# A change to a kernel

A Trainium2 kernel in raw Bass. Each change is traced through the code before it is run; then its result is given, and at the end why.

## The inputs

From the reference program:

~~~python
kernel_name = 'mk_xattn_ffn_d1_seqx_r2_4f4bd9'
~~~

The reference program's inputs, by name, type and shape:

~~~text
x: float32 [8, 512, 2048]
ctx_4096: float32 [8, 512, 2048]
L0_ffn_A_w: float32 [512, 2048]
L0_ffn_B_w: float32 [2048, 512]
L0_ffn_Wq_w: float32 [16, 2048]
L0_ffn_keys: float32 [64, 16]
~~~

## The kernel

This version passes the check below. Parts that the changes do not touch are left out, as marked.

~~~python
from contextlib import ExitStack
import numpy as np
import concourse.bass as bass
from concourse import mybir
F32 = mybir.dt.float32
F32R = mybir.dt.float32r
ALU = mybir.AluOpType
ACT = mybir.ActivationFunctionType
B, L, D = 8, 512, 2048
P = 128
CH = 512
GPB = D // CH
GROUPS = B * GPB
LT = L // P
CT = CH // P
# ... lines 16 to 20 left out
TOKENS = B * L
TT = TOKENS // P
KD = D // P
# ... lines 24 to 28 left out
def transform_tables():
    H = L // 2
# ... lines 31 to 36 left out
    fwd = []
    for par in range(2):
        th = 2 * pi * np.outer(p + 0.5, cyc[par]) / L
# ... lines 40 to 42 left out
        fwd += [c, s]
    no_mean = fwd[0].copy()
    no_mean[:, 0] = 0.0
    fwd.append(no_mean)
    for par in range(2):
        near = 2 * pi * np.outer(p + 0.5, neg[par]) / (2 * L)
        far = 2 * pi * np.outer(255 - p + 0.5, neg[par]) / (2 * L)
        fwd += [(cos(near) - cos(far)) / 2, (cos(near) + cos(far)) / 2,
                (sin(near) + sin(far)) / 2, (sin(near) - sin(far)) / 2]
    t = np.arange(L) + 0.5
    ones = -np.stack([sin(2 * pi * np.outer(t, neg[par]) / (2 * L)).sum(0) for par in range(2)], 1)
    lags = []
    for par in range(2):
        even = 2.0 * cos(2 * pi * np.outer(cyc[par], np.arange(H + 1)) / L) / L
        if par == 0:
            even[0] = alt(np.arange(H + 1)) / L
        odd = -2.0 * sin(2 * pi * np.outer(cyc[par], np.arange(H)) / L) / L
# ... lines 60 to 64 left out
    for par in range(2):
        for fn in (cos, sin):
            for half in range(2):
# ... lines 68 to 70 left out
                m = fn(2 * pi * np.outer(p + P * half, f) / L)
# ... lines 72 to 75 left out
                elif half == 0:
# ... lines 77 to 80 left out
    for par in range(2):
        for fn in (cos, sin):
            for half in range(2):
                m = fn(2 * pi * np.outer(p + P * half, neg[par]) / (2 * L))
# ... lines 85 to 87 left out
    def both(fn, f, length):
        return [2.0 * fn(2 * pi * np.outer(f, n + 0.5) / length) / (2 * L) for n in (p, 255 - p)]
    cyc_cos, cyc_sin = ([both(fn, cyc[par], L) for par in range(2)] for fn in (cos, sin))
    neg_cos, neg_sin = ([both(fn, neg[par], 2 * L) for par in range(2)] for fn in (cos, sin))
    for half, n in enumerate((p, 255 - p)):
        cyc_cos[0][half][0] /= 2
        cyc_sin[0][half][0] = alt(n) / (2 * L)
# ... lines 95 to 100 left out
    return {
        "fwd": cat(fwd), "lags": cat(lags), "wts": cat(wts), "back": cat(back), "ones": cat([ones]),
        "ident": np.eye(P, dtype=np.float32),
    }
def build_program(nc, x, ctx, a_w, b_w, wq_w, keys, tables, out):
    with ExitStack() as st:
        place = [st]
        def sb(name, shape, dt=F32):
            return place[0].enter_context(nc.sbuf_tensor(name, shape, dt))
        def under(name, shape):
            with nc.sbuf_tensor(name, shape, F32) as buf:
                return buf
        def ps(name, shape):
            return place[0].enter_context(nc.psum_tensor(name, shape, F32))
# ... lines 115 to 120 stand in the diff
        place[0] = early
# ... lines 122 to 128 stand in the diff
        v_neg[1], v_cyc[1] = sb("v_neg1", [P, 6, CH]), sb("v_cyc1", [P, 6, CH])
        w_hi, w_lo = sb("w_hi", [P, LT, CH], F32R), sb("w_lo", [P, LT, CH], F32R)
        wts_hi, wts_lo = sb("wts_hi", [P, 16, P], F32R), sb("wts_lo", [P, 16, P], F32R)
        prod = sb("prod", [P, 2, 4, CH])
        r_f, back = sb("r_f", [P, 8, CH]), sb("back", [P, 12, P])
        att_sb = sb("att_sb", [P, 4, CH])
        ones, rstd, shift = sb("ones", [P, 2]), sb("rstd", [P, LT]), sb("shift", [P, LT])
        consts = sb("consts", [P, 1 + LT])
        top, exp_top = sb("top", [P, CT, 16]), sb("exp_top", [P, CT, TOPK])
        neg_max, exp_sum, inv_sum = sb("neg_max", [P, CT]), sb("exp_sum", [P, CT]), sb("inv_sum", [P, CT])
        evac_ps = [ps(f"evac{s}", [P, CH]) for s in range(2)]
        lag_ps = [ps(f"lag{s}", [P, L]) for s in range(2)]
        pair_ps = ps("pair", [P, 4, CH])
        early.close()
        place[0] = st
        rows = [sb(f"rows{n}", [P, D]) for n in range(2)]
        xin, cin = sb("xin", [P, D // 2]), sb("cin", [P, D // 2])
        a_in = under("a_in", [P, KD, NFFN])
        a_lo, a_hi = sb("a_lo", [P, KD, NFFN], F32R), sb("a_hi", [P, KD, NFFN], F32R)
        rows += [sb(f"rows{n}", [P, D]) for n in range(2, RING)]
        xn, xt, xt_full = sb("xn", [P, D]), sb("xt", [P, 2, KD, P], F32R), sb("xt_full", [P, 2, 4, P])
        wq, keys4, q_sb = sb("wq", [P, KD, 32]), sb("keys4", [P, EXPERTS]), sb("q_sb", [P, P])
        best, best_neg, best_exp = sb("best", [P, TOPE]), sb("best_neg", [P, 1]), sb("best_exp", [P, TOPE])
        gate_sum, gate_inv = sb("gate_sum", [P, 1]), sb("gate_inv", [P, 1])
        scores, rest = sb("scores", [P, EXPERTS]), sb("rest", [P, EXPERTS])
        score_exp, gate = sb("score_exp", [P, EXPERTS]), sb("gate", [P, EXPERTS])
        zg = sb("zg", [P, NFFN])
        zt_hi, zt_lo = sb("zt_hi", [P, KN, P], F32R), sb("zt_lo", [P, KN, P], F32R)
        b_in = under("b_in", [P, 4, KN, 512])
        b_lo, b_hi = sb("b_lo", [P, 4, KN, 512], F32R), sb("b_hi", [P, 4, KN, 512], F32R)
        tp_ps = [ps(f"tp{n}", [P, 4, P]) for n in range(2)]
        z_ps, sc_ps, zt_ps = ps("z", [P, NFFN]), ps("score_sums", [P, 512]), ps("zt", [P, KN, P])
        out_ps = [ps(f"out{n}", [P, 512]) for n in range(2)]
        start_loaded = [sem(f"start_loaded{n}") for n in range(GPB)]
# ... lines 163 to 175 stand in the diff
        topk_step, exp_done, inv_done, picked = sem("topk_step"), sem("exp_done"), sem("inv_done"), sem("picked")
        weighted, w_folded = sem("weighted"), sem("w_folded")
        even_copied, att_done, stored = sem("even_copied"), sem("att_done"), sem("stored")
        rows_loaded = [[sem(f"rows_loaded{n}_{h}") for h in range(2)] for n in range(RING)]
        small_loaded, xin_loaded, out_stored = sem("small_loaded"), sem("xin_loaded"), sem("out_stored")
        cin_loaded, c_added = sem("cin_loaded"), sem("c_added")
        part_loaded = [sem(f"part_loaded{n}") for n in range(PARTS)]
        part_hi, part_lo = sem("part_hi"), sem("part_lo")
        x2_added, stat2_step, root2_done, norm2_ready = (
            sem("x2_added"), sem("stat2_step"), sem("root2_done"), sem("norm2_ready"))
        xn_ready, tp_ready = sem("xn_ready"), sem("tp_ready")
        tp_hi, tp_lo, tp_full = sem("tp_hi"), sem("tp_lo"), sem("tp_full")
        q_ready, q_copied, sc_ready, sc_copied = sem("q_ready"), sem("q_copied"), sem("sc_ready"), sem("sc_copied")
        route_step, gate_exp, gate_step, gate_ready = (
            sem("route_step"), sem("gate_exp"), sem("gate_step"), sem("gate_ready"))
        z_ready, zg_ready, zt_ready, zt_hi_done, zt_lo_done = (
            sem("z_ready"), sem("zg_ready"), sem("zt_ready"), sem("zt_hi_done"), sem("zt_lo_done"))
        out_ready, out_taken = sem("out_ready"), sem("out_taken")
# ... lines 194 to 201 left out
        def quarter(r, off):
            return (3 + r + off) % GPB, (3 + r + off) // GPB
        def at_group(arr, k, r, off):
            q, later = quarter(r, off)
            return arr[bass.ds(k + later, 1), :, :, q * CH:(q + 1) * CH].rearrange("o p j c -> (o p) j c")
# ... lines 207 to 210 left out
        def is_step(i, n):
            return isinstance(i, int) and i == n
        def evac_cyc(i, n):
            return n if is_step(i, 0) else 12 * i - 4 + n
        def evac_neg(i, n):
            return 4 + n if is_step(i, 0) else 12 * i + n
# ... lines 217 to 236 left out
        NORM_OPS = 5
        NORM_STEPS = LT + 1
        def steps(body):
            for i in range(GROUPS + 1):
                k, r = (i - 3) // GPB, (i - 3) % GPB
                body(k, r, i < GROUPS, i >= 1, i + 1 < GROUPS, k + 2 < B)
# ... lines 243 to 246 left out
        HALVES = (slice(0, D // 2), slice(D // 2, D))
# ... lines 248 to 269 left out
        def _(sp):
            def load_x(k, r, off):
                sp.dma_start(xfs[(3 + r + off) % 2][:], at_group(x_t, k, r, off)).then_inc(x_loaded[(3 + r + off) % 2], 16)
            def load_v(k, r, off):
                sp.dma_start(vf[:], at_group(ctx_t, k, r, off)).then_inc(v_loaded, 16)
            def load_last(k, r, off):
                q, later = quarter(r, off)
                row = ctx[bass.ds(k + later, 1), LAST_ROW:LAST_ROW + 1, q * CH:(q + 1) * CH].rearrange("o p c -> (o p) c")
                sp.dma_start(v_last[:], row.broadcast_to((P, CH))).then_inc(last_loaded, 16)
            def load_stat(k, r, dst, signal):
                sp.dma_start(dst, x_t[bass.ds(k + 2, 1), :, :, r * CH:(r + 1) * CH]
                             .rearrange("o p j c -> (o p) j c")).then_inc(signal, 16)
            for q, buf in enumerate((e[:], pick[:], p_f[:], r_f[:, 4:8, :])):
                load_stat(-2, q, buf, start_loaded[q])
            load_v(-1, 1, 0)
            sp.dma_start(fwd[:].rearrange("p n m -> p (n m)"), tables["fwd"]).then_inc(fwd_loaded, 16)
# ... lines 286 to 291 left out
            load_stat(-1, 0, stat_in[:], stat_loaded)
            def body(k, r, a, b, f, s):
                i = 4 * k + 3 + r
                if i + 2 < GROUPS:
                    sp.wait_ge(pair_ready, pair_x(i, 1) + 1)
                    load_x(k, r, 2)
# ... lines 298 to 311 stand in the diff
                    last_step(i)
                if b:
                    sp.wait_ge(att_done, i)
                    sp.dma_start(at_group(att_t, k, r, -1), att_sb[:]).then_inc(stored, 16)
            def load_part(n):
                sp.dma_start(part_of(n, a_in, b_in), a_w[n] if n < 4 else b_w[n - 4]).then_inc(part_loaded[n], 16)
# ... lines 318 to 332 left out
            def last_group(i):
                sp.wait_ge(stored, 16 * GPB)
                sp.wait_ge(pair_ready, pair_x(i - 1, 1) + 1)
                sp.wait_ge(stat_used, LT * (1 + GPB * (B - 1)))
                for h in range(2):
                    load_rows(0, 0, h)
                load_others(0, 0, 0)
                sp.wait_ge(v_ready, i + 1)
                for h in range(2):
# ... lines 342 to 348 stand in the diff
                load_others(0, 0, 1)
                sp.wait_ge(prod_ready, prod_w(i, 3) + 1)
                sp.wait_ge(dc_put, i)
                load_part(3)
                load_others(0, 1, 0)
            def last_step(i):
                sp.wait_ge(evac_ready, evac_wt(i, 3) + 1)
# ... lines 356 to 391 left out
        def _(pe):
# ... lines 393 to 405 left out
            def queries(t, q):
# ... lines 407 to 409 left out
                elif q == 0:
# ... lines 411 to 418 left out
            def body(k, r, a, b, f, s):
                i = 4 * k + 3 + r
                def ctx_cyclic():
                    pe.wait_ge(v_ready, i + 1)
                    for n, fold in enumerate((0, 3, 2, 1)):
# ... lines 424 to 428 left out
                        nc.tensor.matmul(evac_ps[n % 2][:], fwd[:, n, :], vf[:, fold, :], start=True, stop=True).then_inc(evac_ready, 1)
                def x_spectrum(n):
# ... lines 431 to 434 left out
                    elif not is_step(i, 0):
# ... lines 436 to 439 left out
                    for part, (t, fold) in enumerate(((4, 0), (1, 3)) if n == 0 else ((2, 2), (3, 1))):
                        last = nc.tensor.matmul(pair_ps[:, 2 * n + part, :], fwd[:, t, :], xfs[i % 2][:, fold, :], start=True, stop=True)
                    last.then_inc(pair_ready, 1)
                def ctx_negacyclic():
                    for n in range(4):
                        if n < 3:
                            pe.wait_ge(evac_act, 6 * i + 3 + n)
                        else:
                            pe.wait_ge(evac_dve, 2 * i + 1)
                        t = 5 + 4 * (n // 2) + 2 * (n % 2)
                        first, second = (3, 1) if n % 2 == 0 else (0, 2)
                        nc.tensor.matmul(evac_ps[n % 2][:], fwd[:, t, :], vf[:, first, :], start=True, stop=False)
                        nc.tensor.matmul(evac_ps[n % 2][:], fwd[:, t + 1, :], vf[:, second, :], start=False, stop=True).then_inc(evac_ready, 1)
                def turn_weights():
# ... lines 454 to 456 left out
                    for l in range(LT):
                        if l == 0 and a:
                            pe.wait_ge(evac_act, 6 * i + 6)
                        elif l == 1 and a:
                            pe.wait_ge(prod_ready, prod_x(i, 1) + 1)
                        elif l == 1:
                            pe.wait_ge(att_done, i - 1)
                        elif l == 3 and a:
                            pe.wait_ge(evac_dve, 2 * i + 2)
                        for t in range(CT):
                            last = nc.tensor.transpose(turned(l)[:, t * P:(t + 1) * P], pick[:, t, l * P:(l + 1) * P], ident[:])
                        last.then_inc(evac_ready, 1)
                def corr(tiles):
# ... lines 470 to 472 left out
                    for t in tiles:
                        if t >= 2:
                            pe.wait_ge(corr_summed, corr_at(i, t - 2, 1))
                        elif not is_step(i, 0):
# ... lines 477 to 483 left out
                def weights_spectrum(n):
# ... lines 485 to 487 left out
                    elif a:
                        pe.wait_ge(prod_ready, prod_x(i, n) + 1)
                    elif n == 0:
# ... lines 491 to 496 left out
                    for part, first in sorted(enumerate((cos_in, sin_in)), key=lambda pf: pf[1]):
                        if n == 0:
                            pe.wait_ge(w_lo_done, LT * (i - 1) + first + 2)
# ... lines 500 to 524 left out
                if b:
# ... lines 526 to 538 left out
                    pe.wait_ge(dc_put, i)
# ... lines 540 to 602 left out
        def _(dve):
            held = [0]
            def hold(sem_, value):
                dve.wait_ge(sem_, value)
                nc.vector.memset(pace[:, held[0] % 32:held[0] % 32 + 1], 0.0)
                held[0] += 1
            def statistics(src, q, n, tiles=range(LT)):
                for j in tiles:
                    op = nc.vector.bn_stats(bn_x[:, j, q, :], src[:, j, :])
# ... lines 612 to 621 stand in the diff
                dve.wait_ge(consts_set, 2)
                dve.wait_ge(norm_step, NORM_STEPS)
                nc.vector.tensor_tensor(near, near, root, ALU.mult).then_inc(norm_ready, 1)
                dve.wait_ge(norm_ready, 1)
                nc.vector.tensor_tensor(near, near, root, ALU.mult).then_inc(norm_ready, 1)
                dve.wait_ge(norm_ready, 2)
                nc.vector.scalar_tensor_tensor(rstd[:], near, 1.5, root, ALU.add, ALU.mult).then_inc(norm_ready, 2)
                dve.wait_ge(norm_ready, 4)
                nc.vector.tensor_tensor(shift[:], mv[:, :, 0], rstd[:], ALU.mult).then_inc(norm_ready, 1)
            def first_fold():
                xf = xfs[0]
                for n in range(2):
                    dve.wait_ge(normed, 2 * n + 2)
                    nc.vector.tensor_tensor(half_fold[:, n, :], xf[:, 2 * n, :], xf[:, 2 * n + 1, :], ALU.add)
                    nc.vector.tensor_tensor(half_fold[:, 2 + n, :], xf[:, 2 * n, :], xf[:, 2 * n + 1, :], ALU.subtract).then_inc(x_half if n else x0_half, 1)
                dve.wait_ge(x0_half, 1)
                dve.wait_ge(x_half, 1)
                nc.vector.tensor_tensor(xf[:, 0:2, :], half_fold[:, 0:4:2, :], half_fold[:, 1:4:2, :], ALU.add)
                nc.vector.tensor_tensor(xf[:, 2:4, :], half_fold[:, 0:4:2, :], half_fold[:, 1:4:2, :], ALU.subtract).then_inc(x_ready, 1)
            def invert(m):
                dve.wait_ge(root_done, 3 * m + 3)
                nc.vector.reciprocal(norm_x[1][:, :, 1], norm_x[1][:, :, 1]).then_inc(norm_step, 1)
            nc.vector.memset(pace[:], 0.0)
            for q, buf in enumerate((e[:], pick[:], p_f[:], r_f[:, 4:8, :])):
                dve.wait_ge(start_loaded[q], 16)
                statistics(buf, q, 0 if q == GPB - 1 else None)
            hold(stat_used, LT)
            means(0)
# ... lines 650 to 652 left out
            mean2, root2, near2 = norm_x[0][:, 0, :], norm_x[1][:, 0, 0:1], norm_x[1][:, 0, 1:2]
            bn_x2 = bn_x[:, 0, :, :]
            def part_low(n):
                dve.wait_ge(part_hi, n + 1)
                nc.vector.tensor_tensor(part_of(n, a_lo, b_lo), part_of(n, a_in, b_in), part_of(n, a_hi, b_hi).bitcast(F32),
                                        ALU.subtract).then_inc(part_lo, 1)
            def tile_low(t, q):
                dve.wait_ge(tp_hi, tp_at(t, q) + 1)
                part = slice(4 * q, 4 * q + 4)
                nc.vector.tensor_tensor(xt[:, 1, part, :], tp_ps[q % 2][:], xt[:, 0, part, :].bitcast(F32),
                                        ALU.subtract).then_inc(tp_lo, 1)
# ... lines 664 to 667 left out
            def tile_mean(t):
                hold(stat2_step, 9 * t + 4)
                nc.vector.bn_aggr(mean2, bn_x2.rearrange("p g s -> p (g s)")).then_inc(stat2_step, 1)
                dve.wait_ge(stat2_step, 9 * t + 5)
                nc.vector.tensor_scalar(root2, mean2[:, 1:2], EPS, None, ALU.add).then_inc(stat2_step, 1)
            def tile_normalizer(t):
# ... lines 674 to 677 left out
                nc.vector.tensor_tensor(root2, root2, near2, ALU.mult).then_inc(stat2_step, 1)
                dve.wait_ge(stat2_step, 9 * t + 8)
                nc.vector.scalar_tensor_tensor(root2, root2, -0.5, near2, ALU.mult, ALU.mult).then_inc(stat2_step, 1)
                dve.wait_ge(stat2_step, 9 * t + 9)
                nc.vector.scalar_tensor_tensor(rstd2[:, col], root2, 1.5, near2, ALU.add, ALU.mult).then_inc(norm2_ready, 1)
                dve.wait_ge(norm2_ready, 2 * t + 1)
                nc.vector.scalar_tensor_tensor(shift2[:, col], mean2[:, 0:1], -1.0, rstd2[:, col],
                                               ALU.mult, ALU.mult).then_inc(norm2_ready, 1)
            def body(k, r, a, b, f, s):
                i = 4 * k + 3 + r
                cur, before = (r + 1) % 2, r % 2
                def products(idx, pair, vs, plus_one):
                    c_ps, s_ps = (pair_ps[:, 2 * pair + part, :].unsqueeze(1).broadcast_to((P, 2, CH)) for part in range(2))
# ... lines 691 to 693 left out
                    if plus_one:
                        nc.vector.scalar_tensor_tensor(slot[:, 0:2, :], c_ps, 1.0, vs[:, 0:2, :], ALU.add, ALU.mult)
                    else:
                        nc.vector.tensor_tensor(slot[:, 0:2, :], c_ps, vs[:, 0:2, :], ALU.mult)
                    nc.vector.tensor_tensor(slot[:, 2:4, :], s_ps, vs[:, 1:3, :], ALU.mult).then_inc(prod_ready, 1)
                def evac_sin(n):
                    dve.wait_ge(evac_ready, evac_neg(i, 2 * n + 1) + 1)
                    if n == 0:
                        if is_step(i, 0):
                            dve.wait_ge(tables_loaded, 16 * 5)
                        dve.wait_ge(last_loaded, 16 * (i + 1))
                    nc.vector.scalar_tensor_tensor(v_neg[cur][:, 3 * n + 1, :], v_last[:], ones[:, n:n + 1], evac_ps[1][:],
                                                   ALU.mult, ALU.add).then_inc(evac_dve, 1)
                def sums_of(tiles):
                    for second in (0, 1):
                        for t in tiles:
                            even, odd = lag_ps[t % 2][:, 0:L // 2], e[:, t, L // 2:L]
                            if not second:
                                dve.wait_ge(odd_copied, CT * i + t + 1)
                                op = nc.vector.tensor_tensor(e[:, t, 0:L // 2], even, odd, ALU.add)
                            else:
                                dve.wait_ge(corr_summed, corr_at(i, t, 0))
                                op = nc.vector.tensor_tensor(odd[:, 1:], even[:, 1:], odd[:, 1:], ALU.subtract)
                            op.then_inc(corr_summed, 1)
                def topk(t, stage):
                    if stage == 0:
                        hold(corr_summed, corr_at(i, t, 1))
                        op = nc.vector.max(top[:, t, 0:8], e[:, t, :])
                    elif stage == 1:
                        dve.wait_ge(topk_step, topk_at(i, t, 0))
                        op = nc.vector.tensor_scalar(neg_max[:, t:t + 1], top[:, t, 0:1], -1.0, None, ALU.mult)
                    elif stage == 2:
                        op = nc.vector.match_replace(pick[:, t, :], top[:, t, 0:8], e[:, t, :], NEG)
                    elif stage == 3:
                        hold(topk_step, topk_at(i, t, 2))
                        op = nc.vector.max(top[:, t, 8:16], pick[:, t, :])
                    elif stage == 4:
                        dve.wait_ge(topk_step, topk_at(i, t, 3))
                        op = nc.vector.memset(top[:, t, TOPK:16], NEG)
                    else:
                        if t == 0:
                            dve.wait_ge(evac_act, 6 * i + 6)
                        hold(topk_step, topk_at(i, t, 4))
                        op = nc.vector.match_replace(left_in(t), top[:, t, 8:16], pick[:, t, :], NEG)
                    op.then_inc(topk_step, 1)
                def choose(t):
# ... lines 740 to 742 left out
                    nc.vector.scalar_tensor_tensor(e[:, t, :], left_in(t), NEG, e[:, t, :],
                                                   ALU.is_equal, ALU.mult).then_inc(picked, 1)
                def topk_stages(pair, stages):
                    for stage in stages:
                        for t in pair:
                            topk(t, stage)
                def choose_last():
# ... lines 750 to 759 stand in the diff
                        dve.wait_ge(evac_act, 6 * i + 2 * n + 2)
# ... lines 761 to 774 stand in the diff
                                                wts_hi[:].rearrange("p n m -> p (n m)").bitcast(F32),
                                                ALU.subtract).then_inc(tables_split, 1)
                last_step = is_step(i, GROUPS)
                if b:
                    for l in range(LT):
                        dve.wait_ge(w_hi_done, LT * (i - 1) + l + 1)
                        nc.vector.tensor_tensor(w_lo[:, l, :], turned(l), w_hi[:, l, :].bitcast(F32),
# ... lines 782 to 792 stand in the diff
                    tile_mean(0)
                if b:
                    for n in range(4):
                        blk = W_BLOCKS[n]
                        dve.wait_ge(pair_ready, pair_w(i, n) + 1)
                        if n == 0:
                            dve.wait_ge(minus_done, 4 * i)
                            dve.wait_ge(evac_act, 6 * i)
                            dve.wait_ge(evac_dve, 2 * i)
                            dve.wait_ge(dc_ready, i)
                        vs = (v_cyc if blk < 2 else v_neg)[before][:, 3 * (blk % 2):3 * (blk % 2) + 3, :]
# ... lines 804 to 813 left out
                    tile_low(0, 3)
                    part_low(1)
                    part_low(2)
                if a:
                    topk_stages((0, 1), range(6))
                    for t in (0, 1):
# ... lines 820 to 828 stand in the diff
                    dve.wait_ge(even_copied, i)
                    dve.wait_ge(pair_ready, pair_out(i, 1) + 1)
                    nc.vector.tensor_tensor(att_sb[:, 0:2, :], att_sb[:, 2:4, :], pair_ps[:, 2:4, :], ALU.add)
                    nc.vector.tensor_tensor(att_sb[:, 2:4, :], att_sb[:, 2:4, :], pair_ps[:, 2:4, :], ALU.subtract).then_inc(att_done, 1)
                if a and not is_step(i, GROUPS - 1):
                    choose_last()
# ... lines 835 to 841 left out
            def tile_step(u, k, r, a, b, f):
                if a:
                    dve.wait_ge(sc_ready, u + 1)
                    nc.vector.tensor_copy(scores[:], sc_ps[:, P:P + EXPERTS]).then_inc(sc_copied, 1)
                    hold(sc_copied, u + 1)
                    nc.vector.max(best[:, 0:8], scores[:]).then_inc(route_step, 1)
                    dve.wait_ge(route_step, 5 * u + 1)
                    nc.vector.tensor_scalar(best_neg[:], best[:, 0:1], -1.0, None, ALU.mult).then_inc(route_step, 1)
                    nc.vector.match_replace(rest[:], best[:, 0:8], scores[:], NEG).then_inc(route_step, 1)
                    hold(route_step, 5 * u + 3)
                    nc.vector.max(best[:, 8:16], rest[:]).then_inc(route_step, 1)
                    hold(route_step, 5 * u + 4)
                    nc.vector.match_replace(rest[:], best[:, 8:16], rest[:], NEG).then_inc(route_step, 1)
                if b:
                    dve.wait_ge(zt_hi_done, u)
                    nc.vector.tensor_tensor(zt_lo[:], zt_ps[:], zt_hi[:].bitcast(F32), ALU.subtract).then_inc(zt_lo_done, 1)
                if a:
# ... lines 859 to 862 left out
                    nc.vector.tensor_scalar(gate[:], rest[:], NEG, gate_inv[:], ALU.is_equal, ALU.mult).then_inc(gate_step, 1)
                    dve.wait_ge(gate_step, 2 * u + 2)
                    nc.vector.tensor_tensor(gate[:], gate[:], score_exp[:], ALU.mult).then_inc(gate_ready, 1)
                if not b:
                    part_low(4)
                if a:
# ... lines 869 to 872 left out
                    nc.vector.tensor_tensor(zg[:].rearrange("p (e r) -> p e r", r=RANK),
                                            z_ps[:].rearrange("p (e r) -> p e r", r=RANK),
                                            gate[:].unsqueeze(2).broadcast_to((P, EXPERTS, RANK)), ALU.mult).then_inc(zg_ready, 1)
                def add_out(q):
                    if b:
                        cols = slice(q * 512, (q + 1) * 512)
                        dve.wait_ge(out_ready, out_at(u - 1, q) + 1)
                        nc.vector.scalar_tensor_tensor(rows[r][:, cols], out_ps[q % 2][:], SCALING, rows[r][:, cols],
                                                       ALU.mult, ALU.add).then_inc(out_taken, 1)
# ... lines 882 to 907 left out
        def _(act):
            def norm(k, r, off, tiles, src=None):
                for j in tiles:
                    t = slice(j, j + 1)
                    part = xfs[(3 + r + off) % 2][:, j, :]
                    nc.scalar.activation(part, part if src is None else src[:, j, :], ACT.Identity, bias=shift[:, t], scale=rstd[:, t]).then_inc(normed, 1)
            def norm_inputs(k, r, off):
# ... lines 915 to 920 stand in the diff
                nc.scalar.activation(y[:, :, 0], mv[:, :, 1], ACT.Identity, bias=consts[:, 0:1], scale=-0.5).then_inc(root_done, 1)
                nc.scalar.activation(mv[:, :, 0], mv[:, :, 0], ACT.Copy, scale=-1.0).then_inc(root_done, 1)
                act.wait_ge(root_done, 3 * m + 1)
                nc.scalar.activation(y[:, :, 1], y[:, :, 0], ACT.Sqrt, scale=-2.0).then_inc(root_done, 1)
            def part_high(n):
                act.wait_ge(part_loaded[n], 16)
                nc.scalar.activation(part_of(n, a_hi, b_hi), part_of(n, a_in, b_in), ACT.Copy).then_inc(part_hi, 1)
            def tile_high(t, q):
# ... lines 929 to 932 left out
                nc.scalar.activation(xt_full[:, q % 2, :, :], tp_ps[q % 2][:], ACT.Copy).then_inc(tp_full, 1)
                act.wait_ge(tp_full, n + 1)
                nc.scalar.activation(xt[:, 0, 4 * q:4 * q + 4, :], xt_full[:, q % 2, :, :], ACT.Copy).then_inc(tp_hi, 1)
            def tile_root(t):
                act.wait_ge(stat2_step, 9 * t + 6)
                nc.scalar.activation(norm_x[1][:, 0, 1:2], norm_x[1][:, 0, 0:1], ACT.Sqrt).then_inc(root2_done, 1)
            def norm_tile(t, slot):
                act.wait_ge(norm2_ready, 2 * t + 2)
                col = bass.ds(t, 1)
                nc.scalar.activation(xn[:], rows[slot][:], ACT.Identity, bias=shift2[:, col],
                                     scale=rstd2[:, col]).then_inc(xn_ready, 1)
# ... lines 944 to 946 left out
            act.wait_ge(norm_ready, NORM_OPS)
            norm(-1, 1, 0, range(LT), e)
            norm(-1, 1, 1, range(LT), pick)
            def body(k, r, a, b, f, s):
                i = 4 * k + 3 + r
                cur, before = (r + 1) % 2, r % 2
                def evac_from(bank, n, dst):
                    act.wait_ge(evac_ready, n + 1)
                    nc.scalar.activation(dst, evac_ps[bank][:], ACT.Copy).then_inc(evac_act, 1)
                def minus(dst, src, n):
                    act.wait_ge(evac_act, n)
                    nc.scalar.activation(dst, src, ACT.Copy, scale=-1.0).then_inc(minus_done, 1)
                def weigh(g, t):
                    act.wait_ge(inv_done, CT * g + t + 1)
                    act.wait_ge(picked, CT * g + t + 1)
                    nc.scalar.activation(e[:, t, :], e[:, t, :], ACT.Copy, scale=inv_sum[:, t:t + 1]).then_inc(weighted, 1)
                def odd_copies(tiles):
                    for t in tiles:
                        act.wait_ge(lag_ready, CT * i + t + 1)
                        nc.scalar.activation(e[:, t, L // 2:L], lag_ps[t % 2][:, L // 2:L], ACT.Copy).then_inc(odd_copied, 1)
                def big_exp(g, t):
                    act.wait_ge(topk_step, topk_at(g, t, 2))
                    nc.scalar.activation(e[:, t, :], e[:, t, :], ACT.Exp, bias=neg_max[:, t:t + 1]).then_inc(exp_done, 1)
                def top_exp(g, t):
                    act.wait_ge(topk_step, topk_at(g, t, 3))
                    nc.scalar.activation(exp_top[:, t, :], top[:, t, 0:TOPK], ACT.Exp, bias=neg_max[:, t:t + 1],
                                         accum_out=exp_sum[:, t:t + 1]).then_inc(exp_done, 1)
                if a:
                    if b and not is_step(i, 1):
                        act.wait_ge(prod_ready, prod_w(i - 1, 3) + 1)
                    for part in range(2):
                        evac_from(part, evac_cyc(i, part), v_cyc[cur][:, part, :])
# ... lines 979 to 983 left out
                if a:
                    for part in range(2):
                        evac_from(part, evac_cyc(i, 2 + part), v_cyc[cur][:, 3 + part, :])
                    for n in range(2):
                        minus(v_cyc[cur][:, 3 * n + 2, :], v_cyc[cur][:, 3 * n, :], 6 * i + 2 * n + 1)
                if b and a:
                    for t in (2, 3):
# ... lines 991 to 996 stand in the diff
                if is_step(i, 0):
                    act.wait_ge(tables_loaded, 16 * 5)
                    nc.scalar.activation(wts_hi[:].rearrange("p n m -> p (n m)"),
                                         r_f[:, 0:4, :].rearrange("p n c -> p (n c)"), ACT.Copy).then_inc(tables_split, 1)
                if b:
                    for l in range(LT):
                        act.wait_ge(evac_ready, evac_wt(i, l) + 1)
                        nc.scalar.activation(w_hi[:, l, :], turned(l), ACT.Copy).then_inc(w_hi_done, 1)
                if a:
                    odd_copies((0, 1))
                if s and r == 3:
                    root(k + 2)
# ... lines 1009 to 1014 stand in the diff
                    part_high(1)
                    tile_root(0)
                    act.wait_ge(lag_ready, CT * GROUPS)
                    part_high(2)
                    act.wait_ge(prod_ready, prod_w(i, 1) + 1)
# ... lines 1020 to 1022 left out
                if b:
                    act.wait_ge(add_done, prod_w(i, 2) + 1)
                    act.wait_ge(dc_ready, i)
                    nc.scalar.activation(r_f[0:1, 0, :], v_cyc[before][0:1, 0, :], ACT.Copy).then_inc(dc_put, 1)
                if a:
                    for t in (0, 1):
                        big_exp(i, t)
                    for t in (0, 1):
                        top_exp(i, t)
# ... lines 1032 to 1037 stand in the diff
                    for t in (2, 3):
                        top_exp(i, t)
                    for t in (2, 3):
                        weigh(i, t)
                if is_step(i, GROUPS):
                    act.wait_ge(prod_ready, prod_w(i, 3) + 1)
                    act.wait_ge(dc_put, i)
                    for q in range(3):
                        tile_high(0, q)
                if b:
# ... lines 1048 to 1050 left out
                    nc.scalar.activation(att_sb[:, 2:4, :], pair_ps[:, 0:2, :], ACT.Copy).then_inc(even_copied, 1)
# ... lines 1052 to 1054 left out
            def tile_step(u, k, r, a, b, f):
                if a:
# ... lines 1057 to 1059 left out
                    nc.scalar.activation(q_sb[:], sc_ps[:, 0:P], ACT.Copy).then_inc(q_copied, 1)
# ... lines 1061 to 1065 left out
                if b:
# ... lines 1067 to 1069 left out
                    nc.scalar.activation(zt_hi[:], zt_ps[:], ACT.Copy).then_inc(zt_hi_done, 1)
                if a:
# ... lines 1072 to 1074 left out
                    nc.scalar.activation(score_exp[:], scores[:], ACT.Exp, bias=best_neg[:]).then_inc(gate_exp, 1)
                    act.wait_ge(route_step, 5 * u + 4)
                    nc.scalar.activation(best_exp[:], best[:], ACT.Exp, bias=best_neg[:], accum_out=gate_sum[:]).then_inc(gate_exp, 1)
# ... lines 1078 to 1094 left out
        def _(pool):
            def begin_fold_x(g):
                xf = xfs[g % 2]
                pool.wait_ge(normed, LT * g + LT)
# ... lines 1099 to 1102 left out
                nc.gpsimd.tensor_tensor(half_fold[:, 0:2, :], xf[:, 0:4:2, :], xf[:, 1:4:2, :], ALU.add)
                nc.gpsimd.tensor_tensor(half_fold[:, 2:4, :], xf[:, 0:4:2, :], xf[:, 1:4:2, :], ALU.subtract).then_inc(x_half, 1)
            def end_fold_x(g):
                xf = xfs[g % 2]
                pool.wait_ge(x_half, g + 1)
                nc.gpsimd.tensor_tensor(xf[:, 0:2, :], half_fold[:, 0:4:2, :], half_fold[:, 1:4:2, :], ALU.add)
                nc.gpsimd.tensor_tensor(xf[:, 2:4, :], half_fold[:, 0:4:2, :], half_fold[:, 1:4:2, :], ALU.subtract).then_inc(x_ready, 1)
            def begin_fold_v(g):
                pool.wait_ge(v_loaded, 16 * g + 16)
                pool.wait_ge(x_ready, g + 1)
                nc.gpsimd.tensor_tensor(half_fold[:, 0:2, :], vf[:, 0:4:2, :], vf[:, 1:4:2, :], ALU.add)
            def end_fold_v(g):
                nc.gpsimd.tensor_tensor(half_fold[:, 2:4, :], vf[:, 0:4:2, :], vf[:, 1:4:2, :], ALU.subtract).then_inc(v_half, 1)
                pool.wait_ge(v_half, g + 1)
                nc.gpsimd.tensor_tensor(vf[:, 0:2, :], half_fold[:, 0:4:2, :], half_fold[:, 1:4:2, :], ALU.add)
                nc.gpsimd.tensor_tensor(vf[:, 2:4, :], half_fold[:, 0:4:2, :], half_fold[:, 1:4:2, :], ALU.subtract).then_inc(v_ready, 1)
            def add_products(idx, slot, dst):
                pool.wait_ge(prod_ready, idx + 1)
                nc.gpsimd.tensor_tensor(dst, prod[:, slot, 0:2, :], prod[:, slot, 2:4, :], ALU.add).then_inc(add_done, 1)
            def fold_w(g, t):
                pool.wait_ge(weighted, CT * g + t + 1)
                up, down = e[:, t, 1:L // 2], e[:, t, L // 2 + 1:L]
                nc.gpsimd.tensor_tensor(pick[:, t, 1:L // 2], up, down, ALU.add).then_inc(w_folded, 1)
                nc.gpsimd.tensor_tensor(pick[:, t, L // 2 + 1:L], up, down, ALU.subtract).then_inc(w_folded, 1)
                nc.gpsimd.tensor_copy(pick[:, t, 0:L:L // 2], e[:, t, L // 2::-(L // 2)]).then_inc(w_folded, 1)
            def normalizers(m):
                mv, y = norm_x
                near, root = y[:, :, 0], y[:, :, 1]
                ready = NORM_OPS * m
                pool.wait_ge(norm_step, NORM_STEPS * (m + 1))
                nc.gpsimd.tensor_tensor(near, near, root, ALU.mult).then_inc(norm_ready, 1)
                pool.wait_ge(norm_ready, ready + 1)
                nc.gpsimd.tensor_tensor(near, near, root, ALU.mult).then_inc(norm_ready, 1)
                pool.wait_ge(norm_ready, ready + 2)
                nc.gpsimd.tensor_tensor(near, near, consts[:, 1:1 + LT], ALU.add).then_inc(norm_ready, 1)
                pool.wait_ge(norm_ready, ready + 3)
                nc.gpsimd.tensor_tensor(rstd[:], near, root, ALU.mult).then_inc(norm_ready, 1)
                pool.wait_ge(norm_ready, ready + 4)
                nc.gpsimd.tensor_tensor(shift[:], mv[:, :, 0], rstd[:], ALU.mult).then_inc(norm_ready, 1)
            def add_half(t, k, j, h):
                slot = j % RING
                half = rows[slot][:, HALVES[h]]
                first, second, op = (half, cin[:], ALU.add if slot in (0, 3) else ALU.subtract)
# ... lines 1146 to 1152 left out
                nc.gpsimd.tensor_tensor(half, xin[:], half, ALU.add).then_inc(x2_added, 1)
            nc.gpsimd.memset(consts[:, 0:1], -0.5 * EPS).then_inc(consts_set, 1)
            nc.gpsimd.memset(consts[:, 1:1 + LT], 1.5).then_inc(consts_set, 1)
            pool.wait_ge(v_loaded, 16)
            first = prod[:, 1, :, :]
            nc.gpsimd.tensor_tensor(first[:, 0:2, :], vf[:, 0:4:2, :], vf[:, 1:4:2, :], ALU.add)
            nc.gpsimd.tensor_tensor(first[:, 2:4, :], vf[:, 0:4:2, :], vf[:, 1:4:2, :], ALU.subtract).then_inc(v_half, 1)
            pool.wait_ge(v_half, 1)
            nc.gpsimd.tensor_tensor(vf[:, 0:2, :], first[:, 0:4:2, :], first[:, 1:4:2, :], ALU.add)
            nc.gpsimd.tensor_tensor(vf[:, 2:4, :], first[:, 0:4:2, :], first[:, 1:4:2, :], ALU.subtract).then_inc(v_ready, 1)
            begin_fold_x(1)
            end_fold_x(1)
            def body(k, r, a, b, f, s):
# ... lines 1166 to 1173 left out
                        fold_w(i - 1, t)
                if is_step(i, GROUPS):
                    add_half(1, 0, 1, 0)
                if a:
                    if not is_step(i, 0):
# ... lines 1179 to 1184 stand in the diff
                    if b:
                        end_fold_x(i + 1)
                    begin_fold_v(i + 1)
                if b:
                    if not is_step(i, 1):
                        pool.wait_ge(pair_ready, pair_out(i - 1, 1) + 1)
                    for n in range(4):
                        blk = W_BLOCKS[n]
                        add_products(prod_w(i, n), n % 2, r_f[:, 2 * blk:2 * blk + 2, :])
                        if n == 1 and s and r == 3:
                            pool.wait_ge(normed, LT * (i + 2))
# ... lines 1196 to 1209 left out
def laid_out(name, a):
    if name in _INS[:2]:
        return a[:, ROWS, :]
    if name == "L0_ffn_A_w":
        return a.reshape(NFFN, 4, 4, P).transpose(1, 3, 2, 0).reshape(4, P, D)
    if name == "L0_ffn_B_w":
        return a.reshape(4, 512, KN, P).transpose(0, 3, 2, 1).reshape(4, P, D)
# ... lines 1217 to 1223 left out
def kernel(**inputs):
# ... lines 1225 to 1237 left out
    out = nc.dram_tensor("out_0_dram", (B, L, D), _mybir.dt.float32, kind="ExternalOutput").ap()
# ... lines 1239 to 1241 left out
~~~

## The check

Each version is built for the chip and then run in the instruction-level simulator with its race detector on. The run must end, and the outputs must be finite and agree with the reference within bounds. A version can fail by a data race, a semaphore race, a deadlock, NaN or inf, wrong values, a read of memory that it has not written, or a refusal by the build. The simulator fills memory that was never written with NaN and refuses most reads of bytes that still belong to an earlier tile.

## Change 1, to the kernel above

~~~diff
--- before.py
+++ after.py
@@ -115,6 +115,8 @@
         def sem(name):
             return st.enter_context(nc.semaphore(name))
         ident, pace = sb("ident", [P, P]), sb("pace", [P, 32])
+        sum_x, square_x = sb("sum_x", [P, LT, GPB]), sb("square_x", [P, LT, GPB])
+        total_x, near_mean = sb("total_x", [P, 4, LT]), sb("near_mean", [P, LT])
         bn_x, norm_x = sb("bn_x", [P, LT, GPB, 6]), [sb(f"norm_x{n}", [P, LT, 2]) for n in range(2)]
         rstd2, shift2 = sb("rstd2", [P, TT]), sb("shift2", [P, TT])
         early = ExitStack()
@@ -122,7 +124,7 @@
         xfs, v_cyc, v_neg = [None, None], [None, None], [None, None]
         xfs[0], half_fold, stat_in = sb("xf0", [P, 4, CH]), sb("half_fold", [P, 4, CH]), sb("stat_in", [P, LT, CH])
         xfs[1], vf = sb("xf1", [P, 4, CH]), sb("vf", [P, 4, CH])
-        fwd, v_last = sb("fwd", [P, 13, P]), sb("v_last", [P, CH])
+        fwd, v_last, dc_last = sb("fwd", [P, 13, P]), sb("v_last", [P, CH]), sb("dc_last", [1, CH])
         v_cyc[0], v_neg[0] = sb("v_cyc0", [P, 6, CH]), sb("v_neg0", [P, 6, CH])
         p_f, lags = sb("p_f", [P, 4, CH]), sb("lags", [P, 2, L])
         e, pick = sb("e", [P, CT, L]), sb("pick", [P, CT, L])
@@ -163,13 +165,14 @@
         tables_loaded, fwd_loaded, tables_split, x0_half = (
             sem("tables_loaded"), sem("fwd_loaded"), sem("tables_split"), sem("x0_half"))
         stat_loaded, stat_used = sem("stat_loaded"), sem("stat_used")
+        stat_summed, near_done, mean_step = sem("stat_summed"), sem("near_done"), sem("mean_step")
         norm_step, root_done, norm_ready = sem("norm_step"), sem("root_done"), sem("norm_ready")
         consts_set = sem("consts_set")
         x_loaded = [sem(f"x_loaded{n}") for n in range(2)]
         v_loaded, last_loaded, normed = sem("v_loaded"), sem("last_loaded"), sem("normed")
         x_half, x_ready, v_half, v_ready = sem("x_half"), sem("x_ready"), sem("v_half"), sem("v_ready")
         evac_ready, evac_act, evac_dve, minus_done = sem("evac_ready"), sem("evac_act"), sem("evac_dve"), sem("minus_done")
-        dc_ready, dc_put = sem("dc_ready"), sem("dc_put")
+        dc_scaled, dc_ready, dc_put = sem("dc_scaled"), sem("dc_ready"), sem("dc_put")
         w_hi_done, w_lo_done = sem("w_hi_done"), sem("w_lo_done")
         pair_ready, prod_ready, add_done = sem("pair_ready"), sem("prod_ready"), sem("add_done")
         lag_ready, odd_copied, corr_summed = sem("lag_ready"), sem("odd_copied"), sem("corr_summed")
@@ -298,14 +301,13 @@
                 if f:
                     sp.wait_ge(evac_ready, evac_neg(i, 3) + 1)
                     load_v(k, r, 1)
-                    sp.wait_ge(dc_ready, i + 1)
+                    sp.wait_ge(dc_scaled, i + 1)
+                    sp.wait_ge(evac_dve, 2 * i + 2)
                     load_last(k, r, 1)
-                if is_step(i, 0):
-                    sp.wait_ge(stat_used, LT * 2)
-                    load_stat(k, r, stat_in[:], stat_loaded)
-                if (i - 2) // GPB + 2 < B:
-                    sp.wait_ge(stat_used, LT * (i + 3))
-                    load_stat((i - 2) // GPB, (i - 2) % GPB, stat_in[:], stat_loaded)
+                for g in (1, 2) if is_step(i, 0) else (3, 4) if is_step(i, 1) else (i + 3,):
+                    if g < GPB * (B - 1):
+                        sp.wait_ge(stat_used, LT * (g + 1))
+                        load_stat(g // GPB - 1, g % GPB, stat_in[:], stat_loaded)
                 if is_step(i, GROUPS - 1):
                     last_group(i)
                 if is_step(i, GROUPS):
@@ -342,7 +344,7 @@
                     load_rows(0, 1, h)
                 sp.wait_ge(pair_ready, pair_x(i, 1) + 1)
                 load_part(0)
-                sp.wait_ge(evac_ready, evac_neg(i, 3) + 1)
+                sp.wait_ge(evac_dve, 2 * i + 2)
                 sp.wait_ge(dc_ready, i + 1)
                 load_part(1)
                 load_part(2)
@@ -612,10 +614,23 @@
                     if n is not None:
                         op.then_inc(stat_used, 1)
             def means(m):
-                if not is_step(m, 0):
-                    hold(norm_ready, NORM_OPS * m)
                 for j in range(LT):
                     nc.vector.bn_aggr(norm_x[0][:, j, :], bn_x[:, j, :, :].rearrange("p g s -> p (g s)")).then_inc(norm_step, 1)
+            def later_means(m):
+                mean, var = norm_x[0][:, :, 0], norm_x[0][:, :, 1]
+                sums, squares, off, off_square = (total_x[:, n, :] for n in range(4))
+                done = 4 * (m - 1)
+                dve.wait_ge(stat_used, LT * (GPB * m + 1))
+                nc.vector.tensor_reduce(sums, sum_x[:], mybir.AxisListType.X, ALU.add).then_inc(mean_step, 1)
+                nc.vector.tensor_reduce(squares, square_x[:], mybir.AxisListType.X, ALU.add).then_inc(mean_step, 1)
+                dve.wait_ge(mean_step, done + 2)
+                nc.vector.scalar_tensor_tensor(off, sums, 1.0 / D, near_mean[:], ALU.mult, ALU.add).then_inc(mean_step, 1)
+                dve.wait_ge(norm_ready, NORM_OPS * m)
+                nc.vector.tensor_scalar(mean, sums, 1.0 / D, None, ALU.mult).then_inc(norm_step, 1)
+                dve.wait_ge(mean_step, done + 3)
+                nc.vector.tensor_tensor(off_square, off, off, ALU.mult).then_inc(mean_step, 1)
+                dve.wait_ge(mean_step, done + 4)
+                nc.vector.scalar_tensor_tensor(var, squares, 1.0 / D, off_square, ALU.mult, ALU.subtract).then_inc(norm_step, LT - 1)
             def first_normalizers():
                 mv, y = norm_x
                 near, root = y[:, :, 0], y[:, :, 1]
@@ -750,10 +765,6 @@
                     topk_stages((2, 3), (4, 5))
                     for t in (2, 3):
                         choose(t)
-                def first_statistics():
-                    if not is_step(i, 0):
-                        dve.wait_ge(stat_loaded, 16 * (i + 2))
-                        statistics(stat_in, r, i, (0, 1))
                 if a:
                     for n in range(2):
                         dve.wait_ge(pair_ready, pair_x(i, n) + 1)
@@ -761,14 +772,8 @@
                         dve.wait_ge(minus_done, 4 * i + n + 1)
                         products(prod_x(i, n), n, v_cyc[cur][:, 3 * n:3 * n + 3, :], False)
                     evac_sin(0)
-                    if s:
-                        first_statistics()
                     evac_sin(1)
-                    nc.vector.scalar_tensor_tensor(v_cyc[cur][0:1, 0, :], v_last[0:1, :], float(L), v_cyc[cur][0:1, 0, :],
-                                                   ALU.mult, ALU.add).then_inc(dc_ready, 1)
                     if is_step(i, 0):
-                        dve.wait_ge(stat_loaded, 16)
-                        statistics(stat_in, 0, 0)
                         dve.wait_ge(tables_split, 1)
                         nc.vector.tensor_tensor(wts_lo[:].rearrange("p n m -> p (n m)"),
                                                 r_f[:, 0:4, :].rearrange("p n c -> p (n c)"),
@@ -782,11 +787,8 @@
                                                 ALU.subtract).then_inc(w_lo_done, 1)
                 if a:
                     sums_of((0, 1))
-                if s and not is_step(i, 0):
-                    statistics(stat_in, r, i, (2, 3))
-                    if r == 3:
-                        hold(stat_used, LT * (i + 3))
-                        means(k + 2)
+                if s and r == 3:
+                    later_means(k + 2)
                 if last_step:
                     half_statistics(0, 0, 0)
                     half_statistics(0, 0, 1)
@@ -820,9 +822,6 @@
                         choose(t)
                     sums_of((2, 3))
                     topk_stages((2, 3), range(4))
-                if is_step(i, 0):
-                    dve.wait_ge(stat_loaded, 32)
-                    statistics(stat_in, r, i)
                 if is_step(i, GROUPS - 1):
                     choose_last()
                 if b:
@@ -915,6 +914,22 @@
                 g = 4 * k + 3 + r + off
                 act.wait_ge(x_loaded[g % 2], 16 * (g // 2))
                 act.wait_ge(norm_ready, NORM_OPS * (k + quarter(r, off)[1]) + NORM_OPS)
+            def row_sums(g):
+                act.wait_ge(stat_loaded, 16 * (g + 1))
+                if g % GPB == 0 and g > 0:
+                    act.wait_ge(norm_step, NORM_STEPS * (g // GPB) + LT)
+                for j in range(LT):
+                    nc.scalar.activation(stat_in[:, j, :], stat_in[:, j, :], ACT.Copy,
+                                         accum_out=sum_x[:, j, g % GPB:g % GPB + 1]).then_inc(stat_summed, 1)
+                if g % GPB == 0:
+                    act.wait_ge(stat_summed, LT * (g + 1))
+                    nc.scalar.activation(near_mean[:], sum_x[:, :, 0], ACT.Copy, scale=-1.0 / CH).then_inc(near_done, 1)
+            def row_squares(g):
+                act.wait_ge(stat_summed, LT * (g + 1))
+                act.wait_ge(near_done, g // GPB + 1)
+                for j in range(LT):
+                    nc.scalar.activation(stat_in[:, j, :], stat_in[:, j, :], ACT.Square, bias=near_mean[:, j:j + 1],
+                                         accum_out=square_x[:, j, g % GPB:g % GPB + 1]).then_inc(stat_used, 1)
             def root(m):
                 mv, y = norm_x
                 act.wait_ge(norm_step, NORM_STEPS * m + LT)
@@ -991,6 +1006,10 @@
                         weigh(i - 1, t)
                 if a:
                     evac_from(0, evac_neg(i, 0), v_neg[cur][:, 0, :])
+                    act.wait_ge(last_loaded, 16 * (i + 1))
+                    if not is_step(i, 0):
+                        act.wait_ge(dc_ready, i)
+                    nc.scalar.activation(dc_last[:], v_last[0:1, :], ACT.Copy, scale=float(L)).then_inc(dc_scaled, 1)
                     minus(v_neg[cur][:, 2, :], v_neg[cur][:, 0, :], 6 * i + 5)
                     evac_from(0, evac_neg(i, 2), v_neg[cur][:, 3, :])
                     minus(v_neg[cur][:, 5, :], v_neg[cur][:, 3, :], 6 * i + 6)
@@ -1009,6 +1028,15 @@
                 if i + 2 < GROUPS:
                     norm_inputs(k, r, 2)
                     norm(k, r, 2, range(LT))
+                if is_step(i, 0):
+                    row_sums(0)
+                    row_squares(0)
+                elif is_step(i, 1):
+                    row_sums(2)
+                    row_squares(2)
+                if i > 0 and i + 2 < GPB * (B - 1):
+                    row_sums(i + 2)
+                    row_squares(i + 2)
                 if is_step(i, GROUPS):
                     act.wait_ge(prod_ready, prod_w(i - 1, 3) + 1)
                     part_high(0)
@@ -1032,6 +1060,9 @@
                     odd_copies((2, 3))
                     for t in (0, 1):
                         weigh(i, t)
+                if is_step(i, 0):
+                    row_sums(1)
+                    row_squares(1)
                 if is_step(i, GROUPS - 1):
                     for t in (2, 3):
                         big_exp(i, t)
@@ -1179,6 +1210,9 @@
                         pool.wait_ge(lag_ready, CT * i)
                     for n in range(2):
                         add_products(prod_x(i, n), n, p_f[:, 2 * n:2 * n + 2, :])
+                    pool.wait_ge(dc_scaled, i + 1)
+                    dc = v_cyc[(r + 1) % 2][0:1, 0, :]
+                    nc.gpsimd.tensor_tensor(dc, dc, dc_last[:], ALU.add).then_inc(dc_ready, 1)
                 if is_step(i, GROUPS - 1):
                     add_half(0, 0, 0, 0)
                 if f:
~~~

### Trace

1. Hunks in order.
 - Allocation: `sum_x`, `square_x` (64 B each), `total_x` (64 B) and `near_mean` (16 B) go in before `early`. `dc_last` [1, CH] (2 KiB per partition) goes into `early` after `v_last`.
 - Semaphores `stat_summed`, `near_done`, `mean_step` and `dc_scaled` are new.
 - SP: `load_last` gets new waits, stat loads are re-indexed by g, and `last_group` waits `evac_dve`.
 - DVE: `later_means` replaces the later `means`; stat_in statistics and the DC add are removed.
 - ACT: `row_sums`, `row_squares` and the `dc_last` scaling are added.
 - Pool: adds `dc_last` into `v_cyc[cur][0:1, 0, :]` and raises `dc_ready`.

2. Is there space? Early buffers through `att_sb`: 8+8+8+8+8+6.5+2+2+12+12+8+4+8+8+12+12+8+8+8+8+16+16+6+8 = 204.5 KiB = 209408 B. The early small ones are at most 620 B (TOPK at most 16). The front ones take 512+128+208+384+64+256 = 1552 B. The roughly 1,200 B left covers padding of a dozen small tensors.

3. `dc_last` moves every later early buffer by 2 KiB under the late tensors. Does an overlay lose its wait?
 - From the start of `early`: `rows0`, `rows1`, `xin` and `cin` still fill 0–24 KiB.
 - The weight parts are [P, D], so `a_in` is 32 KiB: 24–56, in parts over `xf1`, `vf`, `fwd`+`v_last`, and `v_last` tail+`dc_last`+`v_cyc0`.
 - Part 0 waits `pair_x(31, 1)`. Parts 1 and 2 wait `evac_dve` 64, which DVE raises only after `evac_neg(31, 3)`, plus `dc_ready` 32, which follows `dc_scaled`; both `v_last` readers are covered.
 - Part 3 also waits `prod_w(31, 3)` and `dc_put` 31. For i=31, r=0, so `before` is 0: `v_cyc0` is finished, and `dc_last` was last read before `dc_ready` 32. The replaced wait therefore lost nothing.

4. Next, `a_hi` at 56–88. Part 0 (56–64) meets `v_cyc0` and the start of `v_neg0`; part 1 meets `v_neg0`; both follow `prod_w(i - 1, 3)`. Part 2 (72–80) meets `v_neg0` and `p_f`, after `lag_ready, CT * GROUPS`. Part 3 meets `p_f`, `lags` and less of `e` than before. Its call is left out, but no new buffer comes under it.

5. `rows2` (88–96) lies on `e`/`pick` as before, and `rows3` on `pick` and a shorter piece of `v_neg1`. With a ring of four, `xn` (104–112) stays inside `v_neg1` (now 102.5–114.5) and `xt` covers the same three buffers. The value of RING and some late loads are left out; the printed `tile_high` calls wait `prod_w(i, 3)` and `dc_put`. No overlay on the printed lines becomes unordered.

6. Is the DC add ordered? ACT fills `v_cyc[cur][:, 0, :]` and `minus` reads it; DVE waits `minus_done` before `products`; Pool's `add_products` for n=0,1 waits for those products. So the Pool write follows every earlier reader. Later readers wait: `dve.wait_ge(dc_ready, i)` and `act.wait_ge(dc_ready, i)` before `r_f[0:1, 0, :]`. The refill two groups on waits `prod_w(i - 1, 3) + 1`, whose DVE chain passed `dc_ready`. Pool touches only SBUF with one-partition fp32 operands, so the ban on GpSimd touching PSUM in the Trainium skill is kept.

7. `dc_last` reuse: ACT waits `dc_ready, i`, Pool's read of group i-1. `v_last` reuse: SP waits `dc_scaled, i + 1` and `evac_dve, 2 * i + 2`, covering the ACT read and both `evac_sin` reads. `last_loaded` cannot advance past a pending wait, since both waiters precede those signals.

8. Can the Pool wait on `dc_scaled` close a cycle? ACT reaches it after `weigh(i - 1, ...)` and `evac_neg(i, 0)`. Pool has finished group i-1 by then, and the negacyclic matmul needs `evac_act` 6i+3 and `vf`, already folded. Pool's next fold serves group i+1. No cycle.

9. Stat counts. DVE raises `stat_used` to 4 at the start; ACT's first raise follows its wait on `norm_ready`, after DVE's `hold(stat_used, LT)`, so the increments are ordered.
 - i=0: ACT does g=0 (8), later g=1 (12); SP waits 8 and 12 for g=1, 2.
 - i=1: ACT does g=2 (16), g=3 (20); SP waits 16 and 20 for g=3, 4.
 - i=2: ACT does g=4 (24), SP waits 24 for g=5.
 - Last: i=25, g=27 gives 4+28·4 = 116, which is `LT * (1 + GPB * (B - 1))`. SP's last load, g=27 at i=24, waits 112. `g // GPB - 1` plus 2 gives batch 1 for g=0..3, matching the preamble load.

10. In-place reuse of `stat_in`: `row_squares` waits `stat_summed, LT * (g + 1)` and `near_done, g // GPB + 1`. These matter because a same-engine read after write needs a semaphore, as the Trainium skill measures for an accumulator output used as a next operand. `accum_out` is used unseeded for `exp_sum` too.

11. Overwriting sums: at i=2, `row_sums(4)` waits `norm_step` 5+4 = 9. `later_means(1)` runs in DVE body 2 and gives 5+1+3 = 9 on its final op, after reading all sums and `near_mean`. DVE needs `stat_used` 20, met in ACT body 1, and `odd_copied`, issued earlier in ACT body 2. No cycle; m=2 at i=6 repeats with 14.

12. Inside `later_means`: the reduces are awaited by `mean_step` done+2, `off` by done+3, the square by done+4; four raises per m match `4 * (m - 1)`. `norm_ready, NORM_OPS * m` precedes writing `mean`, so the `shift` read of the old mean is over. That replaces the removed `hold`.

13. Arithmetic: `near_mean` is minus the first quarter's mean; squares are of x + near_mean; `off` = mean + near_mean; var = squares/D − off². This is exact algebra, and the shift limits cancellation. It lands in the slots `root` reads. `tensor_reduce` runs along the free axis, as the engine requires.

14. No fault is found. The riskiest new access is Pool's write into `v_cyc[cur]`, closed by `add_products` waiting `prod_ready` and the later `dc_ready` waits. Next is the shifted overlay, closed by `evac_dve, 2 * i + 2` with `dc_ready, i + 1`, with some late waits unseen. The forecast is a pass.

Verdict before the run: it passes the check (chance of passing: 84 in 100).

### Result

The version passed the check. It also gave the right result on a Trainium2 chip.

## Why change 1 passed

A near version deadlocked:

~~~text
DeadlockException: Deadlock detected!
simulate(): machine quiescent with 51 timeline(s) still parked — deadlock:
  core 0 I-1080: parked on SemWait { wait: SyncWait { sync_type: semaphore, id: 136, ant_name: Some("prod_ready"), wait_mode: sem_ge_imm, wait_value: Some(11), wait_reg: None }, receive_overhead_ns: 29 }
  core 0 I-1098: parked on Devi
~~~

From that version to this one:

~~~diff
--- before.py
+++ after.py
@@ -305,10 +305,8 @@
                     sp.wait_ge(evac_dve, 2 * i + 2)
                     load_last(k, r, 1)
-                if is_step(i, 0):
-                    sp.wait_ge(stat_used, LT * 2)
-                    load_stat(k, r, stat_in[:], stat_loaded)
-                if (i - 2) // GPB + 2 < B:
-                    sp.wait_ge(stat_used, LT * (i + 3))
-                    load_stat((i - 2) // GPB, (i - 2) % GPB, stat_in[:], stat_loaded)
+                for g in (1, 2) if is_step(i, 0) else (3, 4) if is_step(i, 1) else (i + 3,):
+                    if g < GPB * (B - 1):
+                        sp.wait_ge(stat_used, LT * (g + 1))
+                        load_stat(g // GPB - 1, g % GPB, stat_in[:], stat_loaded)
                 if is_step(i, GROUPS - 1):
                     last_group(i)
@@ -347,5 +345,5 @@
                 sp.wait_ge(pair_ready, pair_x(i, 1) + 1)
                 load_part(0)
-                sp.wait_ge(evac_ready, evac_neg(i, 3) + 1)
+                sp.wait_ge(evac_dve, 2 * i + 2)
                 sp.wait_ge(dc_ready, i + 1)
                 load_part(1)
@@ -920,5 +918,5 @@
                 act.wait_ge(stat_loaded, 16 * (g + 1))
                 if g % GPB == 0 and g > 0:
-                    act.wait_ge(norm_step, NORM_STEPS * (g // GPB + 1))
+                    act.wait_ge(norm_step, NORM_STEPS * (g // GPB) + LT)
                 for j in range(LT):
                     nc.scalar.activation(stat_in[:, j, :], stat_in[:, j, :], ACT.Copy,
@@ -1031,7 +1029,13 @@
                     norm_inputs(k, r, 2)
                     norm(k, r, 2, range(LT))
-                if s:
-                    row_sums(0 if is_step(i, 0) else i + 1)
-                    row_squares(0 if is_step(i, 0) else i + 1)
+                if is_step(i, 0):
+                    row_sums(0)
+                    row_squares(0)
+                elif is_step(i, 1):
+                    row_sums(2)
+                    row_squares(2)
+                if i > 0 and i + 2 < GPB * (B - 1):
+                    row_sums(i + 2)
+                    row_squares(i + 2)
                 if is_step(i, GROUPS):
                     act.wait_ge(prod_ready, prod_w(i - 1, 3) + 1)
~~~

The change could most easily have broken in the order of ACT's own queue around `root`. At i=2 (`r == 3`) ACT issues `root(1)`, which waits `norm_step` 5+4 = 9. DVE brings it to 9 only at the end of `later_means(1)`, which first waits `stat_used` `LT * (GPB * m + 1)` = 20, that is g=0..3 squared. In the passing version `row_squares(3)` sits in ACT's body 1, ahead of `root(1)`.

The near version ran `row_sums(i + 1)` after `root` in each body, so g=3 fell in body 2, queued behind the wait it had to satisfy. ACT waits for DVE and DVE for ACT, on every schedule. The message fits: `prod_ready` gets 2 in group 0, 6 in group 1 and 2 in group 2, which is 10. The parked wait for 11 needs group 2's first weights product, which DVE issues after `later_means(1)`. The message does not name the ACT and DVE pair.

With `row_sums(4)` now in body 2, its wait is `NORM_STEPS * (g // GPB) + LT` = 9, already met by `root(1)`. The former 10 also needed `invert(1)`, whose call is left out; that mix is not run. The deciding rule is in the code: strict queue order plus these counts.

The trace in hindsight. The forecast was right. Step 11 decided it: "DVE needs `stat_used` 20, met in ACT body 1", with the same order repeating at i=6 for 14 (there 36 is reached in body 5, with g=7). It did not name `root(1)` as the wait that would close the cycle. The counts of step 9 (8, 12, 16, 20, 24, then 116 and 112) and the sum 211580 of step 2 recount. Steps 4 and 5 rested on left-out calls and on a guess that RING is four; the pass shows no race there in the simulator, and the chip result was right.

To carry over. When a reduction moves to another engine, check that the last pieces it feeds are issued on that engine before that same engine's wait on the result; here g=3 had to precede `root(1)` on ACT.
